# A change to a kernel

A Trainium2 kernel in raw Bass. Each change is traced through the code before it is run; then its result is given, and at the end why.

## The inputs

From the reference program:

~~~python
kernel_name = 'mk_gnn_ffn_d1_gnn_r8_0ffe34'
~~~

The reference program's inputs, by name, type and shape:

~~~text
x: float32 [6250, 256]
src: int32 [100000]
dst: int32 [100000]
L0_gnn_W: float32 [256, 256]
L0_gnn_att_src: float32 [8, 32]
L0_gnn_att_dst: float32 [8, 32]
L0_gnn_bias: float32 [256]
L0_gnn_ln_scale: float32 [256]
L0_gnn_ln_bias: float32 [256]
L0_ffn_W_gat: float32 [256, 16]
L0_ffn_att_src: float32 [4, 4]
L0_ffn_att_dst: float32 [4, 4]
L0_ffn_b_gat: float32 [16]
L0_ffn_ln_gamma: float32 [16]
L0_ffn_ln_beta: float32 [16]
L0_ffn_W1: float32 [4, 256, 512]
L0_ffn_b1: float32 [4, 512]
L0_ffn_W2: float32 [4, 512, 256]
L0_ffn_b2: float32 [4, 256]
L0_ffn_edge_index: int32 [2, 131072]
~~~

## The kernel

This version passes the check below. Parts that the changes do not touch are left out, as marked.

~~~python
import concourse.bass as bass
from concourse import mybir
from contextlib import ExitStack
N = 6250
T = 49
NP = T * 128
D = 256
BLK = 128
CH = 4
NSL = 4
CG = 8
HB = 512
HC = 560
HW = HC + 50
LAST = N - 1 - 48 * 128
ONE = 2.0 ** 124 * 1024 / 1052
SPREAD = 16.0
PRE2 = 8
LATE = 3
class Tick:
    def __init__(self, sem):
        self.sem, self.n = sem, 0
    def one(self):
        self.n += 1
        return self.sem, 1
    def now(self):
        return self.sem, self.n
class Graph:
    pass
def build(nc, x_d, src_d, dst_d, W_d, as_d, ad_d, bias_d, lns_d, lnb_d, Wg_d, gas_d, gad_d, bg_d, gam_d, bet_d,
# ... lines 31 to 33 left out
    ALU = mybir.AluOpType
    ACT = mybir.ActivationFunctionType
    X = mybir.AxisListType.X
    ctx = ExitStack()
    with ctx:
        def sb(name, shape, dt=f32):
            return ctx.enter_context(nc.sbuf_tensor(name, shape, dt))
        def pb(name, shape, dt=f32):
            return ctx.enter_context(nc.psum_tensor(name, shape, dt))
        def sem(name):
            return ctx.enter_context(nc.semaphore(name))
        def sems(names):
            return [sem(n) for n in names.split()]
        flags = sb("flags", [1, 16], i32)
        g1, g2 = Graph(), Graph()
        g1.n, g1.E, g1.J, g1.H, g1.C = 1, 100000, 782, 8, 32
        g2.n, g2.E, g2.J, g2.H, g2.C = 2, 131072, 1024, 4, 4
        for q in (g1, g2):
# ... lines 52 to 58 left out
            q.table = nc.dram_tensor(f"table{q.n}", (NP, q.P), f32).ap()
            q.asrc = nc.dram_tensor(f"asrc{q.n}", (NP, q.H), f32).ap()
            q.tm_d = nc.dram_tensor(f"tm{q.n}", (2 * q.K * 128,), i16).ap()
            q.dl = sb(f"dl{q.n}", [128, q.NCH])
            q.dl16 = sb(f"dlh{q.n}", [128, q.NCH], f16) if q.n == 2 else None
            q.tab = sb(f"tab{q.n}", [128, (T + 1) * 2 * q.H])
            q.tmf = sb(f"tmr{q.n}", [128, 2 * q.K * 128], i16)
            q.tm = q.tmf[0:1, :]
# ... lines 67 to 72 left out
        PAIRED = (NC1 - T + 1) // CG * CG
        NSUM1 = PAIRED // 2 + NC1 - PAIRED
        def sums_in(c):
            return c // 2 if c <= PAIRED else PAIRED // 2 + c - PAIRED
        SECT = [41, 42] + list(range(45, NC2 // W2, 3)) + [NC2 // W2]
        NSEC = len(SECT) - 1
        idx1f = sb("idx1", [128, 1664])
        g1.idx = idx1f[:, 0:NC1].bitcast(u32)
        g2.idx = sb("idx2", [128, NC2], u32)
        slots1 = nc.dram_tensor("slots1", (NC1 * BLK, 2), i32).ap()
        rowS_d = nc.dram_tensor("rowS", (J1, BLK), i32).ap()
        rowD_d = nc.dram_tensor("rowD", (J1, BLK), i32).ap()
        cu_d = nc.dram_tensor("cu1", (BLK, T), f32).ap()
        eu_d = nc.dram_tensor("eu1", (T, BLK), f32).ap()
        tu_d = nc.dram_tensor("tu1", (T,), f32).ap()
        Y_d = nc.dram_tensor("Y", (25, 4, 128, 2 * D), f32).ap()
        big = sb("big", [128, (T + 1) * g1.R])
        x_f = sb("x_sb", [128, T * D])
        x_sb = x_f[:, :].rearrange("p (t d) -> p t d", d=D)
        acc1 = big[:, :].rearrange("p (t r) -> p t r", r=g1.R)
        acc2f = sb("acc2", [128, (T + 1) * g2.AR])
        acc2 = acc2f[:, :].rearrange("p (t r) -> p t r", r=g2.AR)
        xT = acc1
        early = sb("early", [128, 4608])
        Wt = early[:, 0:512].rearrange("p (k d) -> p k d", k=2)
        attB = early[:, 512:1024].rearrange("p (k d) -> p k d", k=2)
        fold = early[:, 1024:1536].rearrange("p (k d) -> p k d", k=2)
        xn = early[:, 1536:2048].rearrange("p (k d) -> p k d", k=2)
        xTb = early[:, 2048:2560].rearrange("p (s k n) -> p s k n", s=2, k=2)
        hrow = [early[:, 2560:2824], early[:, 2824:3088], big[:, 12288:12552], big[:, 12552:12816]]
        Wx1 = early[:, 3088:3632].rearrange("p (k d) -> p k d", k=2)
        biasB, lnsB, lnbB = early[:, 3632:3888], early[:, 3888:4144], early[:, 4144:4400]
        Wx2 = sb("Wx2", [128, 2, 24])
        gatB = sb("gatB", [128, 2, 16])
        gB = sb("gB", [128, 3, 16])
        b2B = sb("b2B", [128, 4, D])
        b1c = sb("b1c", [128, 4, 4])
        iota = sb("iota", [128, 128])
        ident = sb("ident", [128, 128])
        ident16 = sb("ident16", [128, 128], b16)
        tri = sb("tri", [128, 128])
# ... lines 114 to 132 left out
        nb1 = sb("nb1", [128, T])
        asall = sb("asall", [128, T, 8])
        mv3, rs3, nb3 = mv1, rs1, nb1
        Gb = sb("Gb", [128, NSL, CH, g1.R])
        Sall = sb("Sall", [128, 3072])
        Sb = Sall[:, 0:2048].rearrange("p (s c n) -> p s c n", s=NSL, c=CH)
        DR = Sall[:, 2048:3072].bitcast(f16).rearrange("p (s n) -> p s n", s=2)
# ... lines 140 to 142 left out
        G1 = [z.rearrange("p (c r) -> p c r", c=CG) for z in
              [Gb[:, :, :, :].rearrange("p s c r -> p (s c r)")[:, CG * g1.R * n:CG * g1.R * (n + 1)] for n in range(2)] +
              [early[:, 1200:1200 + CG * g1.R]]]
        tab31f = early[:, 0:1200].bitcast(b16)
        tab31 = tab31f.rearrange("p (t w h) -> p t w h", w=3, h=16)
        rest31 = Sall[:, 0:800].rearrange("p (t h) -> p t h", h=16)
        adt = sb("adt", [128, CG, 16])
        dlT_d = nc.dram_tensor("dlT1", (K1 * 128, 128), f16).ap()
        bst = Sall[:, 392:392 + 6 * T].rearrange("p (t w) -> p t w", w=6)
        tab3 = g2.dl[:, 0:600].bitcast(b16).rearrange("p (t w h) -> p t w h", w=3, h=8)
        rest3 = Sall[:, 0:400].rearrange("p (t h) -> p t h", h=8)
        ad2 = big[:, T * g1.R:T * g1.R + 128].rearrange("p (c h) -> p c h", h=8)
        sums2 = [asall[:, :, :].rearrange("p t h -> p (t h)")[:, 160 * n:160 * n + 160].rearrange("p (c r) -> p c r", r=20)
                 for n in range(2)]
        zb = sb("zb", [128, NSL, CH, 8])[:, :, :, :]
        zc = sb("zc", [128, NSL, CH, 8])[:, :, :, :]
        rec1 = Sall[:, 0:392].rearrange("p (t h) -> p t h", h=8)
        me, mr, mx = (early[:, 768 * n:768 * n + 768].rearrange("p (s d) -> p s d", s=3) for n in range(3))
        mx3 = early[:, 2304:2816].rearrange("p (s d) -> p s d", s=2)
        hrow2 = early[:, 2816:3328].rearrange("p (s t r) -> p s t r", s=2, t=8)
        bias3, lnb3 = early[:, 4400:4528].bitcast(b16), early[:, 3632:3760].bitcast(b16)
        b3rest, b3part, b3row = Gb[:, 0, 0, 0:256], Gb[:, 1, 0, 0:128].bitcast(b16), Gb[:, 2, 0, 0:128].bitcast(b16)
        ones16 = sb("ones16", [128, 128], b16)
        pbank = [pb(f"pb{i}", [128, 512]) for i in range(8)]
        sbank = [pbank[2], pbank[3], pbank[4]]
        z1b, z1c = (z.rearrange("p s c h -> p (s c h)").rearrange("p (s c h) -> p s c h", s=2, c=CG) for z in (zb, zc))
        def tmp(i, dt, n=1024):
            ap = big[:, i * 1024:i * 1024 + n]
            return ap.bitcast(dt) if dt != f32 else ap
        def xtmp(i, dt, n=1024):
            ap = x_f[:, i * 1024:i * 1024 + n]
            return ap.bitcast(dt) if dt != f32 else ap
# ... lines 175 to 185 left out
        FIRST = 4
        xgroups = [(0, FIRST), (FIRST, 10), (10, 20), (20, 34), (34, T)]
        XEND = [hi - 1 for _, hi in xgroups]
        def stats_by(i):
            return min(FIRST + 2 * (i + 1), i + 20, T)
        XDONE = [min(i for i in range(T) if stats_by(i) >= hi) for _, hi in xgroups]
        NB = 8
# ... lines 193 to 206 left out
        CT = [x_f[:, 7680 + 64 * n:7744 + 64 * n].bitcast(f16) for n in range(2)]
# ... lines 208 to 219 left out
        def turn_at(k):
            return 5 * k + 2
        def column(j):
            return j // HB * HB + j % 16 * (HB // 16) + j % HB // 16
        def hot_at(g):
            return 5 * (g // 4) + g % 4 + 3
        def hot_bank(g):
            return pbank[7 if g < HB // 4 + 2 else 5]
# ... lines 228 to 236 left out
        dlT2_d = nc.dram_tensor("dlT2", (K2 * 128, 128), f16).ap()
        tab3f = g2.dl[:, 0:600].bitcast(b16)
        tabw = g2.dl[:, 600:984].bitcast(b16).rearrange("p (s n) -> p s n", s=2)
        z2 = [z.rearrange("p s c h -> p (s c h)")[:, 0:64].rearrange("p (c h) -> p c h", h=4) for z in (zb, zc)]
        hh = early[:, 0:4096].rearrange("p (s f n) -> p s f n", s=2, f=4)
        Yb = [z.rearrange("p (t d) -> p t d", t=2)
              for z in (idx1f[:, 0:512], idx1f[:, 512:1024], idx1f[:, 1024:1536])]
        NYB = len(Yb)
        groups = [(4 * i, 4) for i in range(12)] + [(48, 1)]
        blk = [(ei, gi) for ei in range(4) for gi in range(13)]
        Yr = [z.rearrange("p (e t d) -> p e t d", e=4, t=2) for z in
              [big[:, 2048 * n:2048 * n + 2048] for n in range(6)] +
              [early[:, 2048 * n:2048 * n + 2048] for n in range(2)] +
              [Gbf[:, 2048 * n:2048 * n + 2048] for n in range(2)]]
        NY = len(Yr)
# ... lines 252 to 258 left out
        def outs(n):
            return min(8 * (n + 1 - len([k for k in pe_pairs if k <= n])), 4 * (T - len(pe_tiles)))
        def wait_read(e, n):
            if n in pe_pairs:
                e.wait_ge(p_dn, len(downs) + pe_tiles.index((n, 1)) + 1)
            else:
                e.wait_ge(v_out, outs(n))
        l_e1, l_e2, l_w, l_row, l_blk, p_tm, s_map1, s_map2, p_hot = sems("l_e1 l_e2 l_w l_row l_blk p_tm s_map1 s_map2 p_hot")
        l_h = sems("l_h0 l_h1 l_h2 l_h3")
        s_c, s_v, s_stage, s_cnt, p_tot, s_pair, s_flag, s_fold = sems(
            "s_c s_v s_stage s_cnt p_tot s_pair s_flag s_fold")
        a_rs, s_mv, s_nb, a_xn, p_tr, v_xT, p_ft, a_hc, v_tw = sems("a_rs s_mv s_nb a_xn p_tr v_xT p_ft a_hc v_tw")
        l_e1d, l_wa = sems("l_e1d l_wa")
        s_pk, p_pk, s_map, p_map, s_ready, s_tab = sems("s_pk p_pk s_map p_map s_ready s_tab")
# ... lines 273 to 287 left out
        tail2 = dict(zip(names2.split(), sems(" ".join(n + "z" for n in names2.split()))))
        main2["l_g"], tail2["l_g"] = sems("l_gg0 l_gg1 l_gg2"), sems("l_gz0 l_gz1 l_gz2")
        main2["l_dr"], tail2["l_dr"] = sems("l_dq0 l_dq1"), sems("l_dz0 l_dz1")
        p_d2, a_d2, l_d2 = sems("p_d2 a_d2 l_d2")
        l_w1, l_y = sems("l_w10 l_w11"), sems("l_y0 l_y1 l_y2")
        p_up, a_gel, p_dn, v_y = sems("p_up a_gel p_dn v_y")
        s_sc, a_sc, v_out, l_o = sems("s_sc a_sc v_out l_o")
        l_yr = sems("l_yr0 l_yr1 l_yr2 l_yr3 l_yr4 l_yr5")
        l_y2 = l_yr + l_x2[0:4]
        zl = acc1[:, 0:T, 256:260]
        prod = Sall[:, 1024:1024 + 16 * T].rearrange("p (t h c) -> p t h c", t=T, c=4)
        DONE2 = SECT[0] * W2
        map1_bank = ((5, 6), (7, 4))
        def sort_order():
            yield 2000, [("keys",)]
            for b in range(T):
                yield 500, [("cmask", b)]
            for n in range(4):
                yield 3000, [("offsets", n)]
            yield 6000, [("map",)]
            yield 4000, [("tails",)]
            for w in range(2):
                yield 1500, [("row", w)]
            for b in range(T + 1):
                yield 2000, ([("pmask", b)] if b < T else []) + ([("pick", b - 1)] if b else [])
            for n in range(7):
                yield 4500, [("fields", n)]
            for n in range(9):
                yield 3300, [("codes", n)]
            yield 3000, [("lanes",)]
            for j in range(2 * HB + 8):
                ops = [("place", j - 8)] if j >= 8 else []
                if j < 2 * HB:
                    ops += [("turn", j // 16)] if j % 16 == 0 else [("hot", j // 4)] if j % 4 == 2 else []
                if 6 <= j < 2 * HB + 6:
                    ops.append(("onehots", j - 6))
                yield 400, ops
                if j == HB + 7:
                    for n in range(4):
                        yield 3000, [("decode", 0, n)]
            for n in range(4):
                yield 3000, [("decode", 1, n)]
# ... lines 330 to 339 left out
        def sort_at(n):
            return sort_slots[n] if n < len(sort_slots) else []
        def ffn_order():
            def up(bi):
                for f in range(4):
                    if groups[blk[bi][1]][1] == 4:
                        yield [("up", bi, f, 0)]
                        yield [("up", bi, f, 1)]
                    else:
                        yield [("up", bi, f, 0), ("up", bi, f, 1)]
            def down(bi):
                for j in range(groups[blk[bi][1]][1]):
                    yield [("down", bi, j)]
# ... lines 353 to 364 left out
        def ffn_at(n):
            return [op for s in ffn_steps[taken[n]:taken[n + 1]] for op in s] if n >= 0 else []
# ... lines 367 to 379 left out
        def sp_tile_map(sp, q, made, value, lt, ll):
            sp.wait_ge(made, value)
            for w in range(2):
                for k in range(q.K):
                    sp.dma_start(q.tm_d[(w * q.K + k) * 128:(w * q.K + k + 1) * 128].rearrange("(p o) -> p o", o=1),
                                 tci[:, w, k:k + 1]).then_inc(lt, 16)
            sp.wait_ge(lt, 16 * 2 * q.K)
            sp.dma_start(q.tm, q.tm_d.rearrange("(a n) -> a n", a=1)).then_inc(ll, 16)
# ... lines 388 to 406 left out
        def sp_rows2(sp, m, n, base):
            r = n - 2 * base
            if r >= 2:
                sp.wait_ge(m["v_st"], r - 1)
            sp.dma_start(DR2[:, n % 2, :], dlT2_d[8 * n:8 * n + 8, :].rearrange("c n -> (c n)").partition_broadcast(128)).then_inc(
                m["l_dr"][n % 2], 16)
# ... lines 413 to 456 left out
        def sync_program(sp):
            def edges_in(buf, ap, o, done):
                n = g1.E - 127 * J1 - o
                for lo, hi in ((0, 112), (112, 127)):
                    sp.dma_start(buf[lo:hi, :], ap[o + lo * J1:o + hi * J1].rearrange("(p j) -> p j", j=J1)).then_inc(done, 16)
                sp.dma_start(buf[127:128, 0:n], ap[o + 127 * J1:g1.E].rearrange("(p j) -> p j", p=1)).then_inc(done, 16)
# ... lines 463 to 483 left out
            for i in range(T):
                sp.wait_ge(a_hc, i + 1)
                sp.dma_start(g1.table[128 * i:128 * i + 128, :], hrow[i % 4]).then_inc(l_h[i % 4], 16)
                if i == 8:
                    sp.dma_start(Wx2[:, :, 0:16], Wg_d.rearrange("(k p) n -> p k n", p=128), **slow).then_inc(l_w, 16)
# ... lines 489 to 498 left out
            sp_true_peaks(sp, g1, 2, 1)
            sp.wait_ge(v_tw, T)
            sp.dma_start(src2, ei_d[0, :].rearrange("(p j) -> p j", j=J2)).then_inc(l_e2, 16)
            sp.dma_start(dst2, ei_d[1, :].rearrange("(p j) -> p j", j=J2)).then_inc(l_e2, 16)
# ... lines 503 to 523 left out
            for g in range(len(GE)):
                n = GE[g] - GL[g] + 1
                sp.wait_ge(a_mid, a_at[("hc", g)])
                sp.dma_start(g2.table[128 * GL[g]:128 * GE[g] + 128, :].rearrange("(t p) r -> p t r", p=128),
                             hrow2[:, g % 2, 0:n, :]).then_inc(l_h[g % 2], 16)
            sp_true_peaks(sp, g2, 3, 1 + 1)
            sp.wait_ge(l_d2, 32)
# ... lines 531 to 549 left out
            def yload(n):
                k = 1 if n == 24 else 2
                if n >= NY:
                    wait_read(sp, n - NY)
                sp.dma_start(Yr[n % NY][:, :, 0:k, :].rearrange("p e t d -> p e (t d)"),
                             Y_d[n, :, :, 0:k * D].rearrange("e p c -> p e c")).then_inc(l_y2[n % NY], 16)
# ... lines 556 to 570 left out
        def sp_true_peaks(sp, q, flagged, ready):
            reg = sp.alloc_register(f"sp_peak{q.n}")
            sp.wait_ge(s_flag, flagged)
            sp.load([reg], flags[0:1, q.n:q.n + 1])
            with sp.If_ne(reg, 0):
                sp.wait_ge(s_ready, ready)
                sp.dma_start(q.asrc.rearrange("(t p) h -> p t h", p=128), asall[:, :, 0:q.H]).then_inc(l_ta[q.n - 1], 16)
            sp.free_register(reg)
        def g_true_peaks(g, q, flagged, ready):
# ... lines 580 to 606 left out
        def pool_program(g):
# ... lines 608 to 655 left out
            for k in range(4):
                g.wait_ge(l_h[k], 16 * (13 if k == 0 else 12))
            for i in range(NG1):
                if i == 3:
# ... lines 660 to 668 left out
            for kind, n in mid_g:
# ... lines 670 to 694 left out
                if kind == "p3":
                    g.tensor_scalar(t, mv[:, o, 0], -1.0, None, ALU.mult).then_inc(*gc.one())
                    g.wait_ge(*gc.now())
                    g.tensor_tensor(nb3[:, o], t, rs[:, o], ALU.mult).then_inc(g_mid, 1)
            g.wait_ge(l_h[0], 16 * 17)
            g.wait_ge(l_h[1], 16 * 15)
            reg, rn = g.alloc_register("g_tail"), g.alloc_register("g_tailn")
            g.wait_ge(s_tails, NSEC)
# ... lines 703 to 706 left out
                g_edges2(g, tail2, SECT[0], SECT[1], SECT[0])
                for n in range(1, NSEC):
                    g.load([rn], flags[0:1, 4 + n:5 + n])
                    with g.If_ne(rn, 0):
                        g_edges2(g, tail2, SECT[n], SECT[n + 1], SECT[0])
            g.free_register(rn)
            g.free_register(reg)
        def a_features(a, q, i, m, rs, nb):
            if i < T:
                if m >= 2:
                    a.wait_ge(p_tr, m - 1)
                a.activation(xn[:, i % 2, :], x_sb[:, i, :], ACT.Identity, scale=rs[:, i:i + 1], bias=nb[:, i:i + 1]).then_inc(a_xn, 1)
            if 0 <= i - 2 < T:
                m2 = m - 2
                a.wait_ge(p_ft, m2 + 1)
                if m2 >= 4:
                    a.wait_ge(l_h[m2 % 4], 16 * (m2 // 4))
                a.copy(asall[:, m2, 0:8], pbank[2 + m2 % 2][:, 256:264])
                a.copy(hrow[m2 % 4], pbank[2 + m2 % 2][:, 0:q.R]).then_inc(a_hc, 1)
        def a_sort(a, op):
            if op[0] == "turn":
                k = op[1]
                a.wait_ge(p_hot, turn_at(k))
                a.copy(CT[k % 2], hot_bank(4 * k)[:, 0:128]).then_inc(a_av, 1)
            if op[0] == "hot":
                g = op[1]
                a.wait_ge(p_hot, hot_at(g))
                if g >= 4:
                    a.wait_ge(p_pl, 4 * (g - 3))
                a.activation(Av[g % 4], hot_bank(g)[:, :], ACT.Relu).then_inc(a_av, 1)
        def a_ffn(a, op):
            if op[0] == "up" and op[3] == 1:
                _, bi, f, _ = op
                ei, gi = blk[bi]
                n, nt, b = 4 * bi + f, groups[gi][1], 5 + (4 * bi + f) % 2
                a.wait_ge(p_up, n + 1)
                if bi >= 2:
                    a.wait_ge(p_dn, last_down[bi - 2] + 1)
                a.activation(hh[:, bi % 2, f, 0:nt * 128], pbank[b][:, 0:nt * 128], ACT.Gelu,
                             bias=b1c[:, ei, f:f + 1]).then_inc(a_gel, 1)
        def a_edges2(a, m, lo, hi, base, fill, tag):
            regs = [a.alloc_register(f"acr{tag}_{k}") for k in range(W2)]
            nf = 0
            def tables(i, u):
                r = i - base
                a.load(regs[u * CH:u * CH + CH], g2.tm[0:1, i * W2 + u * CH:i * W2 + u * CH + CH])
                if u == 0 and r >= 2:
                    a.wait_ge(m["p_ad"], 4 * (r - 2) + 4)
                for k in range(u * CH, u * CH + CH):
                    t = a.copy(tabw[:, i % 2, 24 * k:24 * k + 24],
                               tab3f[:, bass.ds(a.snap(regs[k], min_val=0, max_val=T * 24), 24)])
                t.then_inc(m["a_tw"], 1)
# ... lines 759 to 772 left out
                            nf += 1
            for r in regs:
                a.free_register(r)
        def scalar_program(a):
            a.wait_ge(s_c, 11)
            def deviations(k):
                lo, hi = xgroups[k]
                a.wait_ge(s_mv, k + 1)
                a.activation(rs1[:, lo:hi], mv1[:, lo:hi, 1], ACT.Sqrt, bias=epsc[:, :]).then_inc(a_rs, 1)
            a.activation(rs1[:, 0:1], epsc[:, :], ACT.Sqrt).then_inc(a_rs, 1)
            a.wait_ge(a_rs, 1)
            deviations(0)
            for i in range(T + 2):
                for k in range(1, len(xgroups)):
                    if i == XDONE[k] + 1:
                        deviations(k)
                for k in range(len(xgroups)):
                    if i == xgroups[k][0]:
                        a.wait_ge(s_nb, k + 1)
                a_features(a, g1, i, i, rs1, nb1)
            a.wait_ge(s_map, 5)
            a.wait_ge(l_d1, 16)
            a.wait_ge(l_h[2], 16 * 12)
            a.wait_ge(l_h[3], 16 * 12)
            for k in range(11):
                a.activation(big[:, 1200 * k:1200 * k + 1200], ones[:, 0:1].broadcast_to([128, 1200]), ACT.Copy,
                             scale=0.0).then_inc(a_rs, 1)
            for i in range(NG1 + 1):
                e = i - 1
                if i >= 1:
                    a.wait_ge(p_tp, e + 1)
                    if e >= 2:
                        a.wait_ge(p_sum, sums_in(CG * (e - 1)))
                    a.copy(S1[:, e % 2, :, :].rearrange("p c n -> p (c n)"), pbank[0][:, :].bitcast(b16)).then_inc(a_w32, 1)
                for k in range(CG):
                    if k == 3 and i >= 1:
# ... lines 809 to 812 left out
            for h, (kn, rows) in enumerate(((4, 128), (4, 128), (1, NC2 - 1024))):
                a.wait_ge(p_d2, h + 1)
                a.copy(dlT2[0:rows, 4 * h:4 * h + kn, :].rearrange("p k n -> p (k n)"),
                       pbank[5 + h][0:rows, 0:128 * kn]).then_inc(a_d2, 1)
            for kind, i in mid_a:
# ... lines 818 to 837 left out
                if kind == "xt":
                    a.wait_ge(p_mid, p_at[("tr", i)])
                    a.copy(xT[:, i, 0:256], pbank[i % 2][:, 0:256]).then_inc(a_mid, 1)
                if kind == "hc":
                    a.wait_ge(p_mid, p_at[("ft", GE[g])])
                    if g >= 2:
                        a.wait_ge(l_h[g % 2], 16 * (13 - g % 2 + g // 2))
                    a.copy(hrow2[:, g % 2, 0:GE[g] - GL[g] + 1, 0:20], mid_F(g)[:, :, 0:20]).then_inc(a_mid, 1)
            a.wait_ge(s_self, 1)
            a.activation(acc2[:, 0:T, 16:20], small4[:, :].rearrange("p (t h) -> p t h", h=4), ACT.Exp).then_inc(a_self, 1)
            a.wait_ge(s_self, 2)
            a.activation(zl, zl, ACT.Exp).then_inc(a_self, 1)
            a.wait_ge(s_start2, 1)
            a.wait_ge(l_h[0], 16 * 17)
            a.wait_ge(l_h[1], 16 * 15)
            for step in ffn_steps[0:PRE2]:
                for op in step:
# ... lines 855 to 877 left out
            for kind, q in out_a:
# ... lines 879 to 885 left out
                else:
                    a.wait_ge(p_dn, len(downs) + q + 1)
                    a.copy(x_sb[:, 2 * n + j, :], pbank[q % 2][:, 0:D]).then_inc(a_sc, 1)
        late2 = Sall
        hk = late2[:, 1472:2256].rearrange("p (t c) -> p t c", t=T)
# ... lines 891 to 898 left out
        GE = [7, 15, 23, 31, 39, 45, 48]
        LASTG = len(GE) - 1
        GL = [0] + [e + 1 for e in GE[:-1]]
        def group_of(i):
            return next(g for g, e in enumerate(GE) if i <= e)
# ... lines 904 to 958 left out
        def mid_A(i):
            return pbank[5 + i % 2][:, 0:256]
        def mid_B(i):
            return pbank[(7, 4)[i % 2]][:, 0:256]
        def mid_F(g):
            return pbank[2 + g % 2][:, 0:24 * (GE[g] - GL[g] + 1)].rearrange("p (t c) -> p t c", c=24)
        def p_features(pe, q, Wx, i, m):
            M = q.F + 2 * q.H
            if i < T:
                pe.wait_ge(a_xn, m + 1)
                if m >= 2:
                    pe.wait_ge(v_xT, m - 1)
                for k in range(2):
                    t = pe.transpose(pbank[m % 2][:, k * 128:k * 128 + 128], xn[:, i % 2, k * 128:k * 128 + 128], ident[:, :])
                t.then_inc(p_tr, 1)
            if 0 <= i - 1 < T:
                i1, m1 = i - 1, m - 1
                pe.wait_ge(v_xT, m1 + 1)
                if m1 == 0:
                    pe.wait_ge(s_fold, 1)
                if m1 >= 2:
                    pe.wait_ge(v_tw, m1 - 1)
                col = xTb[:, i1 % 2, :, :]
                for k in range(2):
                    t = pe.matmul(pbank[2 + m1 % 2][:, 0:M], col[:, k, :], Wx[:, k, :], start=k == 0, stop=k == 1)
                t.then_inc(p_ft, 1)
        def p_map_row(pe, q, made, value, banks):
            pe.wait_ge(made, value)
            for k in range(q.K):
                t = pe.matmul(pbank[banks[k // 4]][0:1, 128 * (k % 4):128 * (k % 4) + 128], tcn[:, k:k + 1], ident[:, :],
                              start=True, stop=True)
            t.then_inc(p_tm, 1)
        def p_peaks(pe, q, n):
            H = q.H
            pe.wait_ge(s_pk, 2 * n + 1)
            pe.transpose(pbank[4][0:2 * H, 0:128], small[:, 0:2 * H], ident[:, :]).then_inc(p_pk, 1)
            pe.wait_ge(s_pk, 2 * n + 2)
            pe.matmul(pbank[4][:, 128:128 + 2 * H], ones[0:2 * H, :], small[0:2 * H, 0:2 * H], start=True, stop=True).then_inc(p_pk, 1)
        def peak_views(q):
            H = q.H
            return (Sb[:, 0, 1, 0:1], Sb[:, 0, 1, 8:8 + H],
                    (x_f[:, 1024:] if q.n == 1 else early)[:, 0:q.NCH * H].rearrange("p (c h) -> p c h", h=H), Sb[:, 1, 0, :],
                    Sb[:, 2:4, :, :].rearrange("p s c n -> p (s c n)")[:, 0:H * 128].rearrange("p (h n) -> p h n", n=128))
        def p_true_peaks(pe, q, flagged, ready):
            H = q.H
# ... lines 1004 to 1018 left out
        def p_sort(pe, op):
# ... lines 1020 to 1063 left out
            if op[0] == "place":
                j = op[1]
                n, w = j % NB, j // HB
                A = Av[j // 4 % 4][:, j % 4 * 128:j % 4 * 128 + 128]
# ... lines 1068 to 1101 left out
            def lookups(n):
                i, u = divmod(n, 4)
                r = i - base
                pe.wait_ge(m["a_tw"], n - 4 * base + 1)
                pe.wait_ge(m["v_st"], 2 * r + u // 2 + 1)
                if r >= 2:
                    pe.wait_ge(m["v_z"], 4 * (r - 2) + 1)
                for k in range(u * CH, u * CH + CH):
                    t = pe.matmul(pbank[i % 2][:, 24 * k:24 * k + 24], ST2[:, k // 8, k % 8, :], tabw[:, i % 2, 24 * k:24 * k + 24],
                                  start=True, stop=True)
                t.then_inc(m["p_ad"], 1)
# ... lines 1113 to 1129 left out
                        if fill:
                            for op in ffn_at(nf):
                                p_ffn(pe, op)
                            nf += 1
        def tensor_program(pe):
            pe.wait_ge(s_c, 10)
            pe.wait_ge(s_cnt, 1)
            pe.matmul(pbank[5][0:NB1, :], astride, bF1[:, 0:512], start=True, stop=True)
            pe.matmul(pbank[6][0:NB1, 0:J1 - 512], astride, bF1[:, 512:J1], start=True, stop=True)
            pe.matmul(pbank[7][0:NB1, 0:1], below, ones[:, 0:1], start=True, stop=True).then_inc(p_tot, 1)
            pe.wait_ge(s_cnt, 2)
            pe.matmul(pbank[7][:, 64:64 + NB1], ones[0:NB1, :], junk[0:NB1, 0:NB1], start=True, stop=True).then_inc(p_tot, 1)
            for i in range(T + 1):
                p_features(pe, g1, Wx1, i, i)
                if i == 6:
                    pe.wait_ge(s_cnt, 3)
                    pe.matmul(pbank[7][:, 128:129], ones[:, :], small[:, 0:1], start=True, stop=True).then_inc(p_tot, 1)
                if i == MAP1:
                    p_map_row(pe, g1, s_pair, 1, (7, 6))
            pe.wait_ge(s_map, 1)
            for n in range(2):
                z3 = (tmp(4, f32, 896) if n == 0 else tmp(3, f32, 896)).rearrange("p (k n) -> p k n", n=128)
                for h, k0 in enumerate((0, 4)):
                    for k in range(min(4, K1 - k0)):
                        t = pe.transpose(pbank[map1_bank[n][h]][:, k * 128:k * 128 + 128], z3[:, k0 + k, :], ident[:, :])
                    t.then_inc(p_map, 1)
            p_peaks(pe, g1, 0)
            p_true_peaks(pe, g1, 2, 1)
            tab31s = tab31f.rearrange("p (t w) -> p t w", w=3)
            regs = [pe.alloc_register(f"per_{k}") for k in range(CG)]
            for i in range(NG1 + 2):
                if 1 <= i <= NG1:
                    pe.wait_ge(v_oT, i)
                    if i >= 2:
                        pe.wait_ge(a_w32, i - 1)
# ... lines 1165 to 1271 left out
        def vector_program(v):
            c = Tick(s_v)
            even, odd = junk[:, 0:T], junk[:, T:2 * T]
            def block_of(out, in_, add):
                v.tensor_scalar(nchi[:, :], in_, float(add), None, ALU.add).then_inc(*c.one())
                v.wait_ge(*c.now())
                v.tensor_scalar(nchi[:, :], nchi[:, :], 7, 1023, ALU.logical_shift_right, ALU.bitwise_and).then_inc(*c.one())
                v.wait_ge(*c.now())
                v.tensor_copy(out, nchi[:, :]).then_inc(*c.one())
                v.wait_ge(*c.now())
            def prefix(cum, n):
                v.tensor_tensor_scan(cum, ones[:, 0:T], n, 0.0, ALU.mult, ALU.add).then_inc(*c.one())
                v.wait_ge(*c.now())
            def even_odd():
                v.tensor_copy(nchi[:, :], nch[:, :]).then_inc(*c.one())
                v.wait_ge(*c.now())
                v.tensor_scalar(nchi[:, :], nchi[:, :], 2046, None, ALU.bitwise_and).then_inc(*c.one())
                v.wait_ge(*c.now())
                v.tensor_copy(even, nchi[:, :]).then_inc(*c.one())
                v.wait_ge(*c.now())
                v.tensor_tensor(odd, nch[:, :], even, ALU.subtract).then_inc(*c.one())
                prefix(thr[:, 0:T], even)
                prefix(thr[:, T:2 * T], odd)
            def from_end():
                v.tensor_scalar(thr[:, T:2 * T], thr[:, T:2 * T], -1.0, float(NC1), ALU.mult, ALU.add).then_inc(*c.one())
                v.wait_ge(*c.now())
# ... lines 1298 to 1334 left out
            def stats(j):
                if j % 12 == 0:
                    v.wait_ge(l_x2[j // 12], 16)
                v.bn_stats(bst[:, j, :], x_sb[:, j, :]).then_inc(*c.one())
            def whole_stats(j):
                v.wait_ge(*c.now())
                v.bn_aggr(mv1[:, j, :], bst[:, j, :]).then_inc(*((s_mv, 1) if j in XEND else c.one()))
# ... lines 1342 to 1365 left out
                whole_stats(j)
            v.wait_ge(l_wa, 16 * 4)
            for w in range(2):
                v.tensor_tensor(fold, Wt, attB[:, w, :].unsqueeze(1).broadcast_to([128, 2, D]), ALU.mult).then_inc(*c.one())
                v.wait_ge(*c.now())
                t = v.tensor_reduce(Wx1[:, :, D + 8 * w:D + 8 * w + 8], fold.rearrange("p k (h c) -> p k h c", c=32), X, ALU.add)
                if w == 0:
                    t.then_inc(*c.one())
                    v.wait_ge(*c.now())
                else:
                    t.then_inc(s_fold, 1)
            rstd(v, c, mv1, rs1, nb1, 0, FIRST, 2)
            for i in range(T + 2):
                now = range(stats_by(i - 1), stats_by(i))
                for j in now:
                    stats(j)
                for k in range(1, len(xgroups)):
                    if i == XDONE[k] + 1:
                        rstd(v, c, mv1, rs1, nb1, xgroups[k][0], xgroups[k][1], k + 2)
                if 0 <= i - 1 < T:
                    m1 = i - 1
                    v.wait_ge(p_tr, m1 + 1)
                    if m1 >= 2:
                        v.wait_ge(p_ft, m1 - 1)
                    v.tensor_copy(xTb[:, m1 % 2, :, :], pbank[m1 % 2][:, 0:256].rearrange("p (k n) -> p k n", k=2)).then_inc(v_xT, 1)
                if 0 <= i - 2 < T:
                    m2 = i - 2
                    v.wait_ge(a_hc, m2 + 1)
                    v.tensor_copy(g1.tab[:, 16 * m2:16 * m2 + 8], pbank[2 + m2 % 2][:, 264:272]).then_inc(v_tw, 1)
                for j in now:
                    whole_stats(j)
                if i == 2:
                    v.wait_ge(l_e1, 96)
                    v.scalar_tensor_tensor(tmp(3, f32, J1), dst1, 1.0, nxt1, ALU.mult, ALU.is_gt, accum_out=small[:, 0:1]).then_inc(s_cnt, 1)
                if i == 10:
                    v.wait_ge(p_tot, 3)
                    v.tensor_copy(flags[0:1, 0:1], pbank[7][0:1, 128:129]).then_inc(s_flag, 1)
                if i == UNS + 12:
                    v.wait_ge(l_w, 16 * 10)
                    for w in range(2):
                        v.tensor_tensor(fold[:, :, 0:16], Wx2[:, :, 0:16], gatB[:, w, :].unsqueeze(1).broadcast_to([128, 2, 16]),
# ... lines 1407 to 1420 left out
            for n in range(2):
                for h, k0 in enumerate((0, 4)):
                    cols = min(NC1 - k0 * 128, 512)
                    v.wait_ge(p_map, 2 * n + h + 1)
                    v.tensor_copy((g1.idx if n == 0 else g1.dl[:, :])[:, k0 * 128:k0 * 128 + cols],
                                  pbank[map1_bank[n][h]][:, 0:cols]).then_inc(s_map, 1)
            v.wait_ge(s_map, 5)
            v.sem_inc(s_ready, 1)
# ... lines 1429 to 1432 left out
            def add(n):
# ... lines 1434 to 1446 left out
                if n:
                    v.wait_ge(v_add, n)
                o = big[:, bass.ds(v.snap(regs[rg + k], min_val=0, max_val=T * g1.R), g1.R)]
                v.tensor_tensor(o, o, sbank[n % 3][:, 0:g1.R], ALU.add).then_inc(v_add, 1)
            def terms(e):
                v.wait_ge(p_ad, e + 1)
                if e:
                    v.wait_ge(v_z, 4 * e)
                v.tensor_reduce(adt[:, :, :], pbank[1][:, 0:CG * 48].rearrange("p (c w h) -> p c h w", w=3, h=16), X,
                                ALU.add).then_inc(v_z, 1)
            def rows(i):
                s = i % 2
                v.wait_ge(l_dr[s], 16 * (i // 2 + 1))
                if i >= 2:
                    v.wait_ge(p_tp, i - 1)
                v.tensor_scalar(ST1[:, s, :, :].rearrange("p c n -> p (c n)"), DR[:, s, :], pidx[:, 0:1], None,
                                ALU.is_equal).then_inc(v_oT, 1)
            def score(e):
                s = e % 2
                ar, zt = z1c[:, s, :, :], z1b[:, s, :, :]
                v.wait_ge(l_g[e % 3], 16 * CG * (e // 3 + 1))
                v.wait_ge(v_z, 4 * e + 1)
                v.tensor_tensor(ar, G1[e % 3][:, :, 256:264], adt[:, :, 0:8], ALU.add).then_inc(v_z, 1)
                v.wait_ge(v_z, 4 * e + 2)
                v.scalar_tensor_tensor(ar, ar, 0.2, ar, ALU.mult, ALU.max).then_inc(v_z, 1)
                v.wait_ge(v_z, 4 * e + 3)
                if e >= 2:
                    v.wait_ge(a_ex, e - 1)
                v.tensor_tensor(zt, ar, adt[:, :, 8:16], ALU.subtract).then_inc(v_z, 1)
            def messages(e, h):
                o = slice(2 * h, 2 * h + 2)
                hv = G1[e % 3][:, o, 0:256].rearrange("p c (h k) -> p c h k", k=32)
                if h == 0:
                    v.wait_ge(a_ex, e + 1)
                v.tensor_tensor(hv, hv, G1[e % 3][:, o, 256:264].unsqueeze(3).broadcast_to([128, 2, 8, 32]), ALU.mult).then_inc(v_msg, 1)
# ... lines 1482 to 1572 left out
            v.wait_ge(v_mid, len(mid_v))
            v.tensor_copy(asall[:, :, 0:4], acc2[:, 0:T, 16:20]).then_inc(*c.one())
            v.wait_ge(*c.now())
            shift_table(v, c, g2, 1)
# ... lines 1577 to 1620 left out
                    def section():
                        v_edges2(v, tail2, SECT[n], SECT[n + 1], SECT[0], False, f"z{n}")
                        v.wait_ge(tail2["v_ad"], (SECT[n + 1] - SECT[0]) * W2)
# ... lines 1624 to 1632 left out
            def bc16(ap):
                return ap.unsqueeze(1).broadcast_to([128, T, 16])
            def col(ap, n):
                return ap.unsqueeze(2).broadcast_to([128, T, n])
            def heads(ap):
                return ap.rearrange("p t (h c) -> p t h c", c=4)
# ... lines 1639 to 1650 left out
            v.wait_ge(*c.now())
            v.tensor_reduce(m1, hk, X, ALU.add).then_inc(*c.one())
            v.wait_ge(*c.now())
            v.tensor_scalar(m1, m1, 1.0 / 16, None, ALU.mult).then_inc(*c.one())
            v.wait_ge(*c.now())
            v.tensor_tensor(hk, hk, col(m1, 16), ALU.subtract).then_inc(s_sc, 1)
            v.wait_ge(s_sc, 1)
            hg = big[:, 2048 * 6:2048 * 6 + T * 16].rearrange("p (t c) -> p t c", t=T)
# ... lines 1659 to 1666 left out
            v.wait_ge(*c.now())
            v.scalar_tensor_tensor(sc4, sc4, 0.25, col(ct, 4), ALU.mult, ALU.mult).then_inc(*c.one())
            v.wait_ge(*c.now())
            v.tensor_tensor(sc4, sc4, bmean.unsqueeze(1).broadcast_to([128, T, 4]), ALU.add).then_inc(*c.one())
            v.wait_ge(*c.now())
            v.tensor_reduce(m1, sc4, X, ALU.max).then_inc(*c.one())
            v.wait_ge(*c.now())
            v.tensor_tensor(r1, sc4, col(m1, 4), ALU.subtract).then_inc(s_sc, 1)
            for n in range(3):
                v.tensor_tensor(over[n], sc4[:, :, 0:3 - n], sc4[:, :, n + 1:4], ALU.is_ge).then_inc(*c.one())
# ... lines 1677 to 1688 left out
            v.wait_ge(*c.now())
            v.tensor_tensor(gate, r1, col(ct, 4), ALU.mult).then_inc(s_sc, 1)
            v.wait_ge(s_sc, 4)
            done = 0
# ... lines 1693 to 1704 left out
        def v_map_row(v, q, made, value, banks, w):
            v.wait_ge(p_tm, value)
            for n, bank in enumerate(banks):
                m = min(512, 128 * q.K - 512 * n)
                o = w * 128 * q.K + 512 * n
                v.tensor_scalar(q.tmf[0:1, o:o + m], pbank[bank][0:1, 0:m], float(2 * q.H if w else q.AR), None,
                                ALU.mult).then_inc(made, 1)
# ... lines 1712 to 1787 left out
        def rstd(v, c, mv, rs, nb, lo, hi, n):
            v.wait_ge(a_rs, n)
            v.reciprocal(rs[:, lo:hi], rs[:, lo:hi]).then_inc(*c.one())
            v.wait_ge(*c.now())
            v.scalar_tensor_tensor(nb[:, lo:hi], mv[:, lo:hi, 0], -1.0, rs[:, lo:hi], ALU.mult, ALU.mult).then_inc(s_nb, 1)
# ... lines 1793 to 1849 left out
        def shift_table(v, c, q, n):
            H = q.H
            tabv = q.tab[:, 0:T * 2 * H].rearrange("p (t w) -> p t w", t=T)
            v.wait_ge(*c.now())
            v.tensor_reduce(small[:, 0:H], asall[:, :, 0:H].rearrange("p t h -> p h t"), X, ALU.max).then_inc(*c.one())
            v.tensor_reduce(small[:, H:2 * H], asall[:, :, 0:H].rearrange("p t h -> p h t"), X, ALU.min).then_inc(*c.one())
            v.wait_ge(*c.now())
            v.tensor_scalar(small[:, H:2 * H], small[:, H:2 * H], -1.0, None, ALU.mult).then_inc(s_pk, 1)
# ... lines 1858 to 1869 left out
            v.tensor_copy(tabv[:, :, H:2 * H], q.peak[:, 0:H].unsqueeze(1).broadcast_to([128, T, H])).then_inc(*c.one())
            v.memset(q.tab[:, T * 2 * H:(T + 1) * 2 * H], 0.0).then_inc(*c.one())
            v.wait_ge(*c.now())
        def finish_shift(v, c, q):
            H = q.H
# ... lines 1875 to 1892 left out
        def v_true_peaks(v, q, own):
            H = q.H
# ... lines 1895 to 1901 left out
            with v.If_ne(reg, 0):
# ... lines 1903 to 1905 left out
                if own:
# ... lines 1907 to 1914 left out
                    v.wait_ge(xs["m"], 4)
                    v.tensor_tensor(tabv[:, :, H:2 * H], zl, asall[:, :, 0:H], ALU.max).then_inc(xs["m"], 1)
                    v.wait_ge(xs["m"], 5)
                else:
                    v.memset(q.tab[:, :].rearrange("p (t w) -> p t w", w=2 * H)[:, :, H:2 * H], -1e30).then_inc(xs["m"], 1)
                    v.wait_ge(xs["m"], 1)
                v.sem_clear(xs["m"])
# ... lines 1922 to 1947 left out
        def v_sort(v, c, op, tile_counts):
            ident2 = ident[:, 0:T]
            if op[0] == "keys":
                v.wait_ge(v_tw, T)
                v.memset(Z16, 0.0).then_inc(*c.one())
                v.tensor_copy(tri16, tri[:, :]).then_inc(*c.one())
# ... lines 1954 to 2137 left out
            if op[0] == "decode":
                w, step = op[1], op[2]
                R, E, M, L, A, Q = (t.bitcast(i32) for t in dcd)
# ... lines 2141 to 2198 left out
        def v_ffn(v, op):
            if op[0] == "down":
                _, bi, j = op
                ei = blk[bi][0]
                n = downs[(bi, j)]
                sl = slot_of[n] % NYB
                v.wait_ge(p_dn, n + 1)
                if slot_of[n] >= NYB:
                    v.wait_ge(l_y[sl], 16 * (slot_of[n] // NYB))
                v.tensor_tensor(Yb[sl][:, j % 2, :], pbank[(4, 7)[n % 2]][:, 0:D], b2B[:, ei, :], ALU.add).then_inc(v_y, 1)
        def v_edges2(v, m, lo, hi, base, fill, tag):
            regs = [v.alloc_register(f"dvr{tag}_{k}") for k in range(8)]
            nf = 0
            def onehot(n):
                i, u = divmod(n, 4)
                r = n - 4 * base
                if r >= 8:
                    v.wait_ge(m["p_sm"], (r - 8) * CH + CH)
                v.tensor_tensor(S2[:, i % 2, u * CH:u * CH + CH, :], iota16[:, 0:128].unsqueeze(1).broadcast_to([128, CH, 128]),
                                g2.dl16[:, n * CH:n * CH + CH].unsqueeze(2).broadcast_to([128, CH, 128]),
                                ALU.is_equal).then_inc(m["v_oh"], 1)
            def rows(i, h):
                r = 2 * (i - base) + h
                v.wait_ge(m["l_dr"][h], 16 * (i - base + 1))
                if r >= 2:
                    v.wait_ge(m["p_ad"], 2 * (r - 2) + 2)
                v.tensor_scalar(ST2[:, h, :, :].rearrange("p c n -> p (c n)"), DR2[:, h, :], pidx[:, 0:1], None,
                                ALU.is_equal).then_inc(m["v_st"], 1)
# ... lines 2227 to 2239 left out
            def messages(i):
                r, G = i - base, Gt2[i % 3]
                hv = G[:, :, 0:16].rearrange("p c (h k) -> p c h k", k=4)
                G = G[:, :, 0:20]
# ... lines 2244 to 2258 left out
            def whole(n):
                v.wait_ge(m["p_sm"], 8 * (n - 2 * base) + 8)
                v.tensor_reduce(sums2[n % 2], pbank[2 + n % 2][:, 0:480].rearrange("p (c w r) -> p c r w", w=3, r=20), X,
                                ALU.add).then_inc(m["v_wh"], 1)
            def add(c):
                rc = c - base * W2
                rg = 4 * (c // CH % 2)
                if c % CH == 0:
                    v.load(regs[rg:rg + 4], g2.tm[0:1, c:c + CH])
                if rc % 8 == 0:
                    v.wait_ge(m["v_wh"], rc // 8 + 1)
                if rc:
                    v.wait_ge(m["v_ad"], rc)
                o = acc2f[:, bass.ds(v.snap(regs[rg + c % CH], min_val=0, max_val=T * g2.AR), 20)]
                v.tensor_tensor(o, o, sums2[c // 8 % 2][:, c % 8, :], ALU.add).then_inc(m["v_ad"], 1)
# ... lines 2274 to 2305 left out
        def _(e):
            sync_program(e)
        @block.scalar
        def _(e):
            scalar_program(e)
        @block.vector
        def _(e):
            vector_program(e)
        @block.tensor
        def _(e):
            tensor_program(e)
        @block.gpsimd
        def _(e):
            pool_program(e)
_INS = ['x', 'src', 'dst', 'L0_gnn_W', 'L0_gnn_att_src', 'L0_gnn_att_dst', 'L0_gnn_bias', 'L0_gnn_ln_scale',
        'L0_gnn_ln_bias', 'L0_ffn_W_gat', 'L0_ffn_att_src', 'L0_ffn_att_dst', 'L0_ffn_b_gat', 'L0_ffn_ln_gamma',
        'L0_ffn_ln_beta', 'L0_ffn_W1', 'L0_ffn_b1', 'L0_ffn_W2', 'L0_ffn_b2', 'L0_ffn_edge_index']
def kernel(**inputs):
# ... lines 2324 to 2329 left out
    for name in _INS:
        a = _np.ascontiguousarray(inputs[name])
        arrays[f"in_{name}_dram"] = a
        args.append(nc.dram_tensor(f"in_{name}_dram", a.shape, _mybir.dt.from_np(a.dtype), kind="ExternalInput").ap())
    args.append(nc.dram_tensor("out_0_dram", (N, D), _mybir.dt.float32, kind="ExternalOutput").ap())
# ... lines 2335 to 2338 left out
~~~

## The check

Each version is built for the chip and then run in the instruction-level simulator with its race detector on. The run must end, and the outputs must be finite and agree with the reference within bounds. A version can fail by a data race, a semaphore race, a deadlock, NaN or inf, wrong values, a read of memory that it has not written, or a refusal by the build. The simulator fills memory that was never written with NaN and refuses most reads of bytes that still belong to an earlier tile.

## Change 1, to the kernel above

~~~diff
--- before.py
+++ after.py
@@ -98,7 +98,7 @@
         attB = early[:, 512:1024].rearrange("p (k d) -> p k d", k=2)
         fold = early[:, 1024:1536].rearrange("p (k d) -> p k d", k=2)
         xn = early[:, 1536:2048].rearrange("p (k d) -> p k d", k=2)
-        xTb = early[:, 2048:2560].rearrange("p (s k n) -> p s k n", s=2, k=2)
+        xTb = [z.rearrange("p (k n) -> p k n", k=2) for z in (early[:, 2048:2304], early[:, 2304:2560], big[:, 9984:10240])]
         hrow = [early[:, 2560:2824], early[:, 2824:3088], big[:, 12288:12552], big[:, 12552:12816]]
         Wx1 = early[:, 3088:3632].rearrange("p (k d) -> p k d", k=2)
         biasB, lnsB, lnbB = early[:, 3632:3888], early[:, 3888:4144], early[:, 4144:4400]
@@ -297,7 +297,7 @@
         zl = acc1[:, 0:T, 256:260]
         prod = Sall[:, 1024:1024 + 16 * T].rearrange("p (t h c) -> p t h c", t=T, c=4)
         DONE2 = SECT[0] * W2
-        map1_bank = ((5, 6), (7, 4))
+        map1_bank = ((5, 6), (7, 3))
         def sort_order():
             yield 2000, [("keys",)]
             for b in range(T):
@@ -716,13 +716,13 @@
                 if m >= 2:
                     a.wait_ge(p_tr, m - 1)
                 a.activation(xn[:, i % 2, :], x_sb[:, i, :], ACT.Identity, scale=rs[:, i:i + 1], bias=nb[:, i:i + 1]).then_inc(a_xn, 1)
-            if 0 <= i - 2 < T:
-                m2 = m - 2
-                a.wait_ge(p_ft, m2 + 1)
-                if m2 >= 4:
-                    a.wait_ge(l_h[m2 % 4], 16 * (m2 // 4))
-                a.copy(asall[:, m2, 0:8], pbank[2 + m2 % 2][:, 256:264])
-                a.copy(hrow[m2 % 4], pbank[2 + m2 % 2][:, 0:q.R]).then_inc(a_hc, 1)
+            if 0 <= i - 3 < T:
+                m3 = m - 3
+                a.wait_ge(p_ft, m3 + 1)
+                if m3 >= 4:
+                    a.wait_ge(l_h[m3 % 4], 16 * (m3 // 4))
+                a.copy(asall[:, m3, 0:8], pbank[2 + m3 % 3][:, 256:264])
+                a.copy(hrow[m3 % 4], pbank[2 + m3 % 3][:, 0:q.R]).then_inc(a_hc, 1)
         def a_sort(a, op):
             if op[0] == "turn":
                 k = op[1]
@@ -782,7 +782,7 @@
             a.activation(rs1[:, 0:1], epsc[:, :], ACT.Sqrt).then_inc(a_rs, 1)
             a.wait_ge(a_rs, 1)
             deviations(0)
-            for i in range(T + 2):
+            for i in range(T + 3):
                 for k in range(1, len(xgroups)):
                     if i == XDONE[k] + 1:
                         deviations(k)
@@ -971,16 +971,15 @@
                 for k in range(2):
                     t = pe.transpose(pbank[m % 2][:, k * 128:k * 128 + 128], xn[:, i % 2, k * 128:k * 128 + 128], ident[:, :])
                 t.then_inc(p_tr, 1)
-            if 0 <= i - 1 < T:
-                i1, m1 = i - 1, m - 1
-                pe.wait_ge(v_xT, m1 + 1)
-                if m1 == 0:
+            if 0 <= i - 2 < T:
+                m2 = m - 2
+                pe.wait_ge(v_xT, m2 + 1)
+                if m2 == 0:
                     pe.wait_ge(s_fold, 1)
-                if m1 >= 2:
-                    pe.wait_ge(v_tw, m1 - 1)
-                col = xTb[:, i1 % 2, :, :]
+                if m2 >= 3:
+                    pe.wait_ge(v_tw, m2 - 2)
                 for k in range(2):
-                    t = pe.matmul(pbank[2 + m1 % 2][:, 0:M], col[:, k, :], Wx[:, k, :], start=k == 0, stop=k == 1)
+                    t = pe.matmul(pbank[2 + m2 % 3][:, 0:M], xTb[m2 % 3][:, k, :], Wx[:, k, :], start=k == 0, stop=k == 1)
                 t.then_inc(p_ft, 1)
         def p_map_row(pe, q, made, value, banks):
             pe.wait_ge(made, value)
@@ -1139,7 +1138,7 @@
             pe.matmul(pbank[7][0:NB1, 0:1], below, ones[:, 0:1], start=True, stop=True).then_inc(p_tot, 1)
             pe.wait_ge(s_cnt, 2)
             pe.matmul(pbank[7][:, 64:64 + NB1], ones[0:NB1, :], junk[0:NB1, 0:NB1], start=True, stop=True).then_inc(p_tot, 1)
-            for i in range(T + 1):
+            for i in range(T + 2):
                 p_features(pe, g1, Wx1, i, i)
                 if i == 6:
                     pe.wait_ge(s_cnt, 3)
@@ -1149,6 +1148,8 @@
             pe.wait_ge(s_map, 1)
             for n in range(2):
                 z3 = (tmp(4, f32, 896) if n == 0 else tmp(3, f32, 896)).rearrange("p (k n) -> p k n", n=128)
+                if n == 1:
+                    pe.wait_ge(v_tw, T - 2)
                 for h, k0 in enumerate((0, 4)):
                     for k in range(min(4, K1 - k0)):
                         t = pe.transpose(pbank[map1_bank[n][h]][:, k * 128:k * 128 + 128], z3[:, k0 + k, :], ident[:, :])
@@ -1375,7 +1376,7 @@
                 else:
                     t.then_inc(s_fold, 1)
             rstd(v, c, mv1, rs1, nb1, 0, FIRST, 2)
-            for i in range(T + 2):
+            for i in range(T + 4):
                 now = range(stats_by(i - 1), stats_by(i))
                 for j in now:
                     stats(j)
@@ -1385,13 +1386,13 @@
                 if 0 <= i - 1 < T:
                     m1 = i - 1
                     v.wait_ge(p_tr, m1 + 1)
-                    if m1 >= 2:
-                        v.wait_ge(p_ft, m1 - 1)
-                    v.tensor_copy(xTb[:, m1 % 2, :, :], pbank[m1 % 2][:, 0:256].rearrange("p (k n) -> p k n", k=2)).then_inc(v_xT, 1)
-                if 0 <= i - 2 < T:
-                    m2 = i - 2
-                    v.wait_ge(a_hc, m2 + 1)
-                    v.tensor_copy(g1.tab[:, 16 * m2:16 * m2 + 8], pbank[2 + m2 % 2][:, 264:272]).then_inc(v_tw, 1)
+                    if m1 >= 3:
+                        v.wait_ge(p_ft, m1 - 2)
+                    v.tensor_copy(xTb[m1 % 3], pbank[m1 % 2][:, 0:256].rearrange("p (k n) -> p k n", k=2)).then_inc(v_xT, 1)
+                if 0 <= i - 4 < T:
+                    m4 = i - 4
+                    v.wait_ge(a_hc, m4 + 1)
+                    v.tensor_copy(g1.tab[:, 16 * m4:16 * m4 + 8], pbank[2 + m4 % 3][:, 264:272]).then_inc(v_tw, 1)
                 for j in now:
                     whole_stats(j)
                 if i == 2:
~~~

### Trace

1. The diff, hunk by hunk.
- `xTb` becomes a list of three [128,2,128] views: `early` 2048:2304, `early` 2304:2560, and the new `big` 9984:10240.
- `map1_bank` second pair goes from (7,4) to (7,3).
- `a_features`: the PSUM reader moves from tile i-2 to tile i-3, with bank `2 + m3 % 3`.
- Scalar loop: T+2 becomes T+3.
- `p_features`: matmul for tile i-2, bank `2 + m2 % 3`, slot `m2 % 3`, wait on `v_tw` at m2-2.
- Tensor loop: T+1 becomes T+2.
- Map transposes: new `pe.wait_ge(v_tw, T - 2)` at n == 1.
- Vector loop: T+2 becomes T+4.
- Vector body: `xTb` written three deep with wait `p_ft` m1-2; the `g1.tab` copy moves to tile i-4.

2. Loop ends with T = 49. PE has i = 0..50, so tile i-2 reaches 48. ACT has i = 0..51, so i-3 reaches 48. DVE has i = 0..52, so i-4 reaches 48. Each of `p_ft`, `a_hc` and `v_tw` ends at 49. In the extra trips `stats_by` stays capped at T, so `now` is empty. The SP loop `sp.wait_ge(a_hc, i + 1)` still gets its 49 counts, and `v_tw` reaches the T that SP waits for.

3. Slots of `xTb`. Tile 0 goes to slot 0, tile 1 to slot 1, tile 2 to slot 2, with no wait needed. Tile 3 rewrites slot 0 after `v.wait_ge(p_ft, 1)`, which means the matmuls of tile 0 are complete. At m1 = 24 the wait is 22, so tile 21 is done, the last reader of slot 0. At m1 = 48 the wait is 46, so tile 45 is done. The matmul of m2 waits `v_xT` m2+1. Both directions are ordered.

4. Feature banks. Tiles 0, 1, 2 use banks 2, 3, 4; tile 3 returns to bank 2 after `pe.wait_ge(v_tw, 1)`. DVE raises `v_tw` to 1 only after reading tile 0, and that read follows `a_hc` 1, which ACT raises on its second copy of tile 0. The Trainium skill's PSUM page states that two engines on one bank and quadrant at once raise a collision, even read against read. Within a bank the order is PE, ACT, DVE, PE, each by a semaphore. At m2 = 48 the wait is 46, tile 45 of bank 2. ACT on tile m and DVE on tile m-1 are in different banks.

5. Transposes still go to banks 0 and 1, with `pe.wait_ge(v_xT, m - 1)`: tile m rewrites the bank that tile m-2 used, and v_xT m-1 covers tile m-2. `xn` is rewritten after `p_tr` m-1, which covers tile m-2. Neither changed.

6. Can the pipeline stall? PE trip i transposes tile i (needs a_xn i+1, v_xT i-1), then multiplies tile i-2 (needs v_xT i-1, v_tw i-4). Those DVE counts come by trip i-1: `xTb` tile i-2 in trip i-1, and `g1.tab` tile i-5 in trip i-1. DVE trip i needs p_tr i (PE trip i-1), p_ft i-3 (PE trip i-2) and a_hc i-3, from ACT trip i-1, which needs p_ft i-3 (PE trip i-2). ACT trip i needs p_tr i-1 and p_ft i-2 (PE trip i-1). Every dependency points to a lower trip, except ACT feeding PE's a_xn in the same trip; ACT does that before its own p_ft wait. No cycle there.

7. The side waits. `XDONE[1]`: stats_by(2) = 10, so ACT and DVE meet at trip 3. DVE's rstd waits for ACT's deviations there, which need only s_mv from DVE trip 2 and ACT trips 0..2. `XDONE[2]` = 7: meeting at trip 8, with ACT trip 7 needing p_ft 5, from PE trip 6, which needs DVE trip 5. PE's `s_cnt` 3 at trip 6 comes from DVE trip 2; DVE's `p_tot` 3 at trip 10 comes from PE trip 6. For `s_pair` at MAP1, the PE's requirement on DVE is trip MAP1-1, the same as before in `v_tw` terms and looser for `v_xT`. The lines of the DVE side are left out.

8. Map transposes. With n = 0 banks 5 and 6 are unchanged. With n = 1 banks 7 and 3 are written. Who read bank 3 last? Tiles with m % 3 == 1: 46 is the last (47 is bank 4, 48 is bank 2). `v_tw` >= 47 covers tiles 0..46, so exactly the last reader of bank 3 is passed, ACT's read included through `a_hc`. DVE raises `v_tw` in its feature loop at trip 50, and the printed `p_map` waits stand after that loop, so the PE wait cannot block DVE in turn.

9. Bank 4 afterwards. `p_peaks` transposes into `pbank[4]`, which tile 47 used. DVE read tile 47 in trip 51. The PE waits `s_pk` >= 1, which a DVE instruction in `shift_table` raises. That instruction stands later on the same queue. The PSUM page says the VectorE queue is strict FIFO, and the vector page says the next DVE operation starts only after the pipe empties, unless it is not held, with the caveat that this is no data-visibility fence for same-engine reads of writes. Here the question is only an earlier PSUM read against a later semaphore, with several waits on DVE's own counts between: `v.wait_ge(*c.now())` in `shift_table` follows reduces issued after the read. The earlier read therefore precedes the count. The call line of `shift_table` for g1 is left out.

10. Bank 3 afterwards: DVE copies the map out with `s_map`, then `v.wait_ge(s_map, 5)`. The bank serves next as `sbank[1]`; the sum matmuls are behind `v_oT`, raised by later DVE work. Bank 4 during the feature loop: printed PE uses in this stretch are banks 5, 6, 7 (counts), and 7, 6 (map row). No printed line touches bank 4 there.

11. The new slot in `big`. Hrow slots sit at 12288:12816, clear of it. `tmp(i)` covers 1024·i; 9984:10240 is the last quarter of `tmp(9)`. Printed users in this phase are tmp(3) (3072..3968) and tmp(4) (4096..4992), both clear. A `tmp(9)` of up to 768 columns would end at 9984; one of J1 = 782 would end at 9998 and overlap 14 columns. The index code and the tmp assignments are left out, so this stays open. At the end, ACT zeroes `big` 0:13200 after `s_map` 5, which DVE raises after `v_tw` 49, hence after the last matmul reading slot 2 (tile 47). That order holds.

12. Operands. `xTb[m2 % 3][:, k, :]` is [128,128] f32 in SBUF, contiguous; the `tensor_copy` output is [128,2,128], matching its PSUM source. The matmul output is 272 columns, under 512. No space is added. Other uses of `xTb` with a tuple index would fail on a list; none is printed.

13. Weighing. Every printed producer and consumer is re-paired with the three-deep rotation, and the reused bank 3 has its own new wait. The riskiest access is PE's write to bank 3 at n == 1, closed by `pe.wait_ge(v_tw, T - 2)`. The remaining doubt is a concurrent unseen user of `big` 9984:10240, which would be a data race. The forecast is a pass.

Verdict before the run: it passes the check (chance of passing: 77 in 100).

### Result

The version passed the check. It also gave the right result on a Trainium2 chip.

## Why change 1 passed

A near version failed with a data race:

~~~text
PsumBankConflict: PSUM bank conflict (core 0): DVE READ(pb2) and the earlier Activation READ(pb2) both use PSUM bank 2, partitions 0-31, and nothing orders them: the earlier instruction is Activation instruction #9 and engine DVE is only synchronized with Activation instructions through #7.
Prior Instruction I-1143 : ACT TensorCopy out=[dt.float32@early_set+2560:[[4608, 128], [1, 264]]] in=[dt.float32@pb2_set:[[512, 128], [1, 264]]]  update:S[a_hc]++1
Current Instruction I-12816 : DVE TensorCopy wait:S[p_ft]>=1 out=[dt.float32@tab1_set:[[800, 128], [1, 8]]] in=[dt.float32@pb2_set+264:[[512, 128], [1, 8]]]  update:S[v_tw]++1
~~~

From that version to this one:

~~~diff
--- before.py
+++ after.py
@@ -298,5 +298,5 @@
         prod = Sall[:, 1024:1024 + 16 * T].rearrange("p (t h c) -> p t h c", t=T, c=4)
         DONE2 = SECT[0] * W2
-        map1_bank = ((5, 6), (7, 4))
+        map1_bank = ((5, 6), (7, 3))
         def sort_order():
             yield 2000, [("keys",)]
@@ -979,5 +979,4 @@
                 if m2 >= 3:
                     pe.wait_ge(v_tw, m2 - 2)
-                    pe.wait_ge(a_hc, m2 - 2)
                 for k in range(2):
                     t = pe.matmul(pbank[2 + m2 % 3][:, 0:M], xTb[m2 % 3][:, k, :], Wx[:, k, :], start=k == 0, stop=k == 1)
@@ -1150,4 +1149,6 @@
             for n in range(2):
                 z3 = (tmp(4, f32, 896) if n == 0 else tmp(3, f32, 896)).rearrange("p (k n) -> p k n", n=128)
+                if n == 1:
+                    pe.wait_ge(v_tw, T - 2)
                 for h, k0 in enumerate((0, 4)):
                     for k in range(min(4, K1 - k0)):
@@ -1391,5 +1392,5 @@
                 if 0 <= i - 4 < T:
                     m4 = i - 4
-                    v.wait_ge(p_ft, m4 + 1)
+                    v.wait_ge(a_hc, m4 + 1)
                     v.tensor_copy(g1.tab[:, 16 * m4:16 * m4 + 8], pbank[2 + m4 % 3][:, 264:272]).then_inc(v_tw, 1)
                 for j in now:
~~~

The easiest place to break is the pair of PSUM readers of one feature bank. For tile 0, ACT reads `pbank[2]` columns 0:264 and DVE reads 264:272. The columns are disjoint, but the PSUM skill page counts read against read on one bank and quadrant as a collision, so columns do not help.

The line that orders them is `v.wait_ge(a_hc, m4 + 1)`: ACT raises `a_hc` on its second, last copy of the tile. The near version had `v.wait_ge(p_ft, m4 + 1)`. That shows only that the matmul is done, which also releases ACT. Its message names that pair: DVE `wait:S[p_ft]>=1` reading pb2+264 against I-1143, the ACT copy with `S[a_hc]++1`. Its extra PE wait on `a_hc` kept a later matmul off ACT's read and did nothing between the two readers.

With `a_hc` back on DVE, `v_tw` implies ACT's read too, so PE's `pe.wait_ge(v_tw, m2 - 2)` alone guards the rewrite three tiles later. Likewise `pe.wait_ge(v_tw, T - 2)`, value 47, covers tiles 0 to 46, and 46 is the last in bank 3, where the second half of the second map now goes.

The near version's map on bank 4 without that wait is not judged by this run: the one message printed concerns tile 0, whose reads come before the map.

The trace in hindsight. The forecast was right. Step 4 decided it: the order PE, ACT, DVE, PE within a bank, with read against read counted as a collision, is exactly what the near version lacked. Step 8 closed the reuse of bank 3 with the right count, 47 for tiles 0 to 46. 

Steps 7, 9 and 11 leaned on left-out lines: the DVE side of `s_pair`, the g1 call of `shift_table`, and the users of `tmp(9)`. The pass settles step 11's open doubt for the simulator's race detector on the paths that ran: no unseen access to `big` 9984:10240 on them races with slot 2. The chip's right result agrees, without proving order.

To carry over. When a rotation of PSUM banks is deepened and two engines read the same bank and quadrant, check that the second reader is ordered behind the first reader's read, by a wait on the first reader's semaphore or on something that follows it, not only behind the matmul, even where their columns are disjoint.
